# A change to a kernel

A Trainium2 kernel in raw Bass. Each change is traced through the code before it is run; then its result is given, and at the end why.

## The inputs

From the reference program:

~~~python
kernel_name = 'mk_sandwich_d2_jaxref_r8_d471f6'
~~~

The reference program's inputs, by name, type and shape:

~~~text
L0_attn_x: float32 [2, 1024, 128]
L0_attn_Wq: float32 [128, 128]
L0_attn_Wk: float32 [128, 128]
L0_attn_Wv: float32 [128, 128]
L0_attn_Wproj: float32 [128, 128]
L0_attn_bproj: float32 [128]
L0_attn_Wpre: float32 [128, 128]
L0_attn_bpre: float32 [128]
L0_attn_pi: float32 [1]
L0_ffn_router_weight: float32 [8, 128]
L0_ffn_ff_pre_act_weight: float32 [8, 512, 128]
L0_ffn_gate_weight: float32 [8, 512, 128]
L0_ffn_ff_post_act_weight: float32 [8, 128, 512]
L1_attn_Wq: float32 [128, 128]
L1_attn_Wk: float32 [32, 128]
L1_attn_Wv: float32 [32, 128]
L1_attn_Wo: float32 [128, 128]
L1_attn_E: float32 [255, 8]
L1_ffn_fc1_A: float32 [32, 128, 64]
L1_ffn_fc1_B: float32 [32, 64, 512]
L1_ffn_fc2_A: float32 [32, 512, 64]
L1_ffn_fc2_B: float32 [32, 64, 128]
L1_ffn_fc1_logits: float32 [32]
L1_ffn_fc2_logits: float32 [32]
~~~

## The kernel

This version passes the check below. Parts that the changes do not touch are left out, as marked.

~~~python
from contextlib import ExitStack, contextmanager
import concourse.bass as bass
from concourse import mybir
from concourse.alu_op_type import AluOpType as ALU
P = 128
B, N, C = 2, 1024, 128
TOK = B * N
NT = TOK // P
QT_N = N // P
H, DH = 16, 8
SPLIT = 3
KR = SPLIT * SPLIT * DH
E, DFF, TOPK = 8, 512, 2
CAP = -(-5 * TOK * TOPK // (4 * E))
FT = DFF // P
CH = 512
NCH = TOK // CH
TC = CH // P
EPS_LN = 1e-5
# ... lines 20 to 22 left out
XC = C + E + 1
BAND = 512
REL = 3 * P
GKV = 4
# ... lines 27 to 32 left out
U32 = mybir.dt.uint32
ACT = mybir.ActivationFunctionType
AX = mybir.AxisListType.X
SCORE_SCALE = DH ** -0.5
class Chain:
    def __init__(self, eng, sem):
        self.eng, self.sem, self.n = eng, sem, 0
    def __call__(self, ins):
        self.n += 1
        ins.then_inc(self.sem, 1)
        self.eng.wait_ge(self.sem, self.n)
class Phase:
    def __init__(self, nc, tag):
        self.nc, self.tag, self.ctx, self.sems = nc, tag, ExitStack(), []
    def sb(self, name, shape, dt=F32):
        return self.ctx.enter_context(self.nc.sbuf_tensor(f"{self.tag}_{name}", shape, dt))
    def pb(self, name, shape, dt=F32):
        return self.ctx.enter_context(self.nc.psum_tensor(f"{self.tag}_{name}", shape, dt))
    def sem(self, name):
        s = self.nc.alloc_semaphore(f"{self.tag}_{name}")
        self.sems.append(s)
        return s
@contextmanager
def phase(nc, tag):
    ph = Phase(nc, tag)
    yield ph
    nc.clear_and_free_semaphores(ph.sems)
    nc.all_engine_barrier()
    ph.ctx.close()
def spread(ap, shape):
    return ap.to_broadcast(shape)
def layer_norm(nc, tag, src, dst=None, add_to=None):
    with phase(nc, tag) as ph:
        normed = ph.sb("normed", [P, NT, C]) if dst is None else dst
        stats, agg = ph.sb("stats", [P, NT, 6]), ph.sb("agg", [P, NT, 2])
        var, rstd = ph.sb("var", [P, NT]), ph.sb("rstd", [P, NT])
        s_var, s_std, s_own = ph.sem("var"), ph.sem("std"), ph.sem("own")
        with nc.Block() as block:
            @block.vector
            def _(dve):
                own = Chain(dve, s_own)
                for t in range(NT):
                    last = nc.vector.bn_stats(stats[:, t, :], src[:, t, :])
                own(last)
                for t in range(NT):
                    last = nc.vector.bn_aggr(agg[:, t, :], stats[:, t, :])
                own(last)
                nc.vector.tensor_scalar(var[:], agg[:, :, 1], EPS_LN, None, ALU.add).then_inc(s_var, 1)
                dve.wait_ge(s_std, 1)
                own(nc.vector.reciprocal(rstd[:], var[:]))
                for t in range(NT):
                    last = nc.vector.tensor_scalar(normed[:, t, :], src[:, t, :], agg[:, t, 0:1], rstd[:, t:t + 1],
                                                   ALU.subtract, ALU.mult)
                own(last)
                if add_to is not None:
                    own(nc.vector.tensor_tensor(add_to[:], add_to[:], normed[:], ALU.add))
            @block.scalar
            def _(act):
                act.wait_ge(s_var, 1)
                nc.scalar.activation(var[:], var[:], ACT.Sqrt).then_inc(s_std, 1)
def query_rows(eng, QT, qd, j, hs):
    src = qd.rearrange("i (d h) n -> (i d) (h n)", d=DH)[:, hs.start * N:hs.stop * N]
    return eng.dma_start(QT[j * SPLIT * DH:(j + 1) * SPLIT * DH, hs, :].rearrange("p h n -> p (h n)"), src)
def key_rows(eng, KT, kd, j, i, vs, nv):
    src = kd[j, 0:nv * DH, :].rearrange("(d v) n -> d (v n)", d=DH)[:, vs.start * N:vs.stop * N]
    r = (j * SPLIT + i) * DH
    return eng.dma_start(KT[r:r + DH, vs, :].rearrange("p v n -> p (v n)"), src)
def project(nc, tag, b, xn, wq, wk, wv, QT, KT, V, idf, qd, kd, s_near, s_rest, scale, far=None, pre=None, logits=None,
# ... lines 101 to 105 left out
    HN = N // 2
    with phase(nc, tag) as ph:
# ... lines 108 to 111 left out
        psT = ph.pb("psT", [P, 2, HN])
# ... lines 113 to 115 left out
        (s_t, s_xT, s_q, s_k, s_v, s_pm, s_pre, s_l, s_even, s_odd, s_one) = (
            ph.sem(n) for n in "t xT q k v pm pre l even odd one".split())
# ... lines 118 to 198 left out
            def _(pool):
                nc.gpsimd.memset(V[:, :, :, DH:DH + 1], 1.0).then_inc(s_one, 1)
                pool.wait_ge(s_one, 1)
# ... lines 202 to 229 left out
def attend_quads(nc, tag, b, QT, KT, V, L, attn, con, s_near, s_rest):
# ... lines 231 to 233 left out
    idf, fold = con["idf"], con["fold4"]
    with phase(nc, tag) as ph:
# ... lines 236 to 243 left out
        psT = ph.pb("psT", [P, 2, N // 2])
        psO = ph.pb("psO", [P, GRP * P])
        psF = ph.pb("psF", [P, GRP, P])
        (s_s, s_z, s_sub, s_t, s_exp, s_pv, s_vh, s_os, s_f, s_rz, s_div, s_clear) = (
            ph.sem(n) for n in "s z sub t exp pv vh os f rz div clear".split())
# ... lines 249 to 340 left out
            def _(pool):
                nc.gpsimd.memset(Vh[:], 0.0).then_inc(s_clear, 1)
                pool.wait_ge(s_clear, 1)
                def quad(hq, first=False):
                    for i in range(NTILE):
                        j = i % J
                        pool.wait_ge(s_z, hq * NTILE + (i + 1))
                        nc.gpsimd.tensor_tensor(touch[:, 2, j:j + 1], m[:, j:j + 1], m[:, j:j + 1], ALU.add)
                        nc.gpsimd.tensor_scalar(Z[:, j, :], Z[:, j, :], -1.0, m[:, j:j + 1], ALU.mult, ALU.add).then_inc(s_sub, 1)
                        if i == 4:
                            if not first:
                                pool.wait_ge(s_pv, hq * QT_N)
                                nc.gpsimd.tensor_tensor(touch[:, 1, 0:1], Vh[:, 0, 0, 31:32], Vh[:, 0, 0, 31:32], ALU.add)
                            nc.gpsimd.tensor_copy(Vh[:, :, :, 0:W], V[:, :, bass.ds(hq * J, J), :]).then_inc(s_vh, 1)
                quad(0, first=True)
                with pool.Fori(1, QUADS) as hq:
                    quad(hq)
# ... lines 358 to 381 left out
def attend_direct(nc, tag, QT, KT, V, attn, con, EBT, scratch, qd, kd, s_near, s_rest, s_parts):
# ... lines 383 to 387 left out
    ZR, AR, PR, RR = 3, 8, 6, 3
    idf, idb, fold = con["idf"], con["idb"], con["fold4"]
    lo = lambda qt: max(qt - 1, 0) * P
    hi = lambda qt: min(qt + 2, QT_N) * P
    band = lambda qt: [kt for kt in range(QT_N) if lo(qt) <= kt * P < hi(qt)]
# ... lines 393 to 405 left out
    with phase(nc, tag) as ph:
# ... lines 407 to 420 left out
        psT = ph.pb("psT", [P, RR, J * P])
        psO = ph.pb("psO", [P, GRP * P])
        (s_rel, s_rows, s_s, s_h, s_m, s_sub, s_mp, s_mt, s_me, s_u, s_exp, s_pv, s_os, s_f, s_rz, s_div, s_clear, s_vh, s_small) = (
            ph.sem(n) for n in "rel rows s h m sub mp mt me u exp pv os f rz div clear vh small".split())
# ... lines 425 to 428 left out
        with nc.Block() as block:
            @block.tensor
            def _(pe):
                held = {}
                def take(n, user):
                    kind, count = held.get(n % RR, ("", 0))
# ... lines 435 to 631 left out
            def _(sp):
# ... lines 633 to 635 left out
                def store(u):
# ... lines 637 to 640 left out
                def fetch(u):
# ... lines 642 to 645 left out
                    src = scratch[u % QT_N]
# ... lines 647 to 653 left out
                for G in range(-3, GROUPS):
                    for j in range(J):
# ... lines 656 to 658 left out
                        if j == 3 and 4 <= G < 4 + NQ:
                            n = G - 4
                            if n == 0:
                                sp.wait_ge(s_parts, 16 * 2 * SPLIT)
                            query_rows(sp, QT[:, 1], qd[1], n // 4, slice(n % 4 * J, (n % 4 + 1) * J)).then_inc(s_load, 16)
                        if j == 3 and 4 + NQ <= G < 4 + NQ + NK:
                            n = G - 4 - NQ
                            key_rows(sp, KT[:, 1], kd[1], n // SPLIT, n % SPLIT, slice(0, 2 * GKV), 2 * GKV).then_inc(s_load, 16)
                        if u < TILES:
                            store(u)
                        if 1 <= u < TILES + 1:
                            fetch(u - 1)
                for i in range(AR):
# ... lines 672 to 748 stand in the diff
        p, w, sel, key = (ph.sb(n, full) for n in "p w sel key".split())
        cand, pick = ph.sb("cand", full), ph.sb("pick", [P, TOPK, NT, E])
        r, r2 = ph.sb("r", [P, NT]), ph.sb("r2", [P, NT])
        wide = ph.sb("wide", [P, NT, E, HI])
        col, junk = ph.sb("col", [P, TOK]), ph.sb("junk", [P, TOK])
        ok, thr, cnt, hot, lo, unit, step, tmp = (ph.sb(n, [P, 1]) for n in "ok thr cnt hot lo unit step tmp".split())
# ... lines 755 to 760 left out
        idx = ph.sb("idx", [P, TOPK, NT], U32)
# ... lines 762 to 774 left out
        psO = ph.pb("psO", [P, 1024])
        wideT = (psA[:, 0:512], psA[:, 512:1024], psP[:, 0, :], psP[:, 1, :])
        psN = psG[:, 0, 0:P]
        psC, psR = psG[:, 1, 0:P], psG[:, 1, P:3 * P].rearrange("p (a k) -> p a k", a=2)
        psK = psG[:, 0, P:3 * P].rearrange("p (a k) -> p a k", a=2)
        ps1, ps2 = psO[:, 0:512], psO[:, 512:1024].rearrange("p (f c) -> p f c", c=C)
# ... lines 781 to 787 stand in the diff
        rev, jfac, onehot0, blk, sub, ones, sel16 = (con[n] for n in "rev jfac j blk below ones sel16".split())
        idf, dump, slot0, again = con["idf"], con["dump"], con["slot0"], con["again"]
        STAGES = 8
        ph.sems.append(s_init)
        kw = xr[:, :, C:C + E]
        units = [(f, half) for f in range(FT) for half in range(2)]
        NU = len(units)
        with nc.Block() as block:
            @block.sync
            def _(sp):
                def weights(e):
                    s = e % 2
                    sp.dma_start(WP[:, s, :], wp[e]).then_inc(s_w[s], 16)
                    sp.dma_start(WG[:, s, :], wg[e]).then_inc(s_w[s], 16)
                    sp.dma_start(WO[:, s], wo[e].rearrange("(f p) h -> p f h", p=P)).then_inc(s_w[s], 16)
                def rows(e):
                    sp.dma_start(xe[:, e % 3], xin[e * CAP:(e + 1) * CAP].rearrange("(p j) c -> p j c", j=SLOTS)).then_inc(s_xe[e % 3], 16)
                sp.dma_start(lr[:], logit_rows).then_inc(s_l, 16)
                sp.dma_start(la[:], logit_all).then_inc(s_l, 16)
                for dst, sem, src in ((A1, s_a1, primitives[0]), (B2, s_b2, primitives[3]), (B1, s_b1, primitives[1]), (A2, s_a2, primitives[2])):
                    sp.dma_start(dst[:], src.rearrange("(k p) n -> p k n", p=P)).then_inc(sem, 16)
                weights(0)
                weights(1)
                sp.wait_ge(s_out, TOPK * NT * 16)
                for e in range(3):
                    rows(e)
                for e in range(2, E):
                    sp.wait_ge(s_o, e - 1)
                    weights(e)
                    if e + 1 < E:
# ... lines 818 to 825 stand in the diff
                own = Chain(dve, s_own)
                ew = lambda a: spread(a[:].unsqueeze(2), full)
                own(v.reduce_max(r[:], logits[:], AX))
                v.tensor_tensor(p[:], logits[:], ew(r), ALU.subtract).then_inc(s_arg, 1)
                dve.wait_ge(s_exp, 1)
                own(v.reduce_sum(r[:], p[:], AX))
# ... lines 832 to 934 left out
                def scale(e):
# ... lines 936 to 952 left out
            def _(act):
# ... lines 954 to 958 left out
                def turn(e):
                    act.wait_ge(s_t, e + 1)
                    if e >= 2:
                        act.wait_ge(s_pg, NU * (e - 1))
                    nc.scalar.activation(he[:, e % 2, :], psA[:, 0:CAP], ACT.Copy).then_inc(s_h, 1)
# ... lines 964 to 974 left out
            def _(pe):
# ... lines 976 to 1009 left out
                def turn(e):
                    pe.wait_ge(s_xe[e % 3], 16 * (e // 3 + 1))
                    if e:
                        pe.wait_ge(s_h, e)
                    for j in range(SLOTS):
                        last = nc.tensor.transpose(psA[:, j * P:(j + 1) * P], xe[:, e % 3, j, 0:C], idf[:])
                    last.then_inc(s_t, 1)
# ... lines 1017 to 1044 left out
            def _(pool):
                g = nc.gpsimd
                pool.wait_ge(s_init, 32)
                for k in range(TOPK):
                    pool.wait_ge(s_idx, k + 1)
                    for t in range(NT):
                        g.indirect_dma_start(out=xin[:], out_offset=bass.IndirectOffsetOnAxis(ap=idx[:, k, t:t + 1], axis=0),
                                             in_=xr[:, t, :], in_offset=None).then_inc(s_out, 16)
                for e in range(E):
                    pool.wait_ge(s_oe, e + 1)
                    if e:
                        pool.wait_ge(s_add, SLOTS * 16 * e)
                    for j in range(SLOTS):
                        ids = xe[:, e % 3, j, XC - 1:XC].bitcast(U32)
# ... lines 1059 to 1103 stand in the diff
    sb = lambda name, shape, dt=F32: keep.enter_context(nc.sbuf_tensor(name, shape, dt))
    scratch = nc.dram_tensor("relative_rows", (QT_N, P, BAND), F32, kind="Internal").ap()
    qd = nc.dram_tensor("query_parts", (B, SPLIT, P, N), BF16, kind="Internal").ap()
# ... lines 1107 to 1113 stand in the diff
    cf = sb("cf", [P, 3 + E + E + DH + 1])
    place, placei, again = sb("place", [P, 1 + E]), sb("placei", [P, 1 + E], U32), sb("again", [P, E, NT])
    fold4 = sb("fold4", [P, 4 * (DH + 1)])
    con = {"idf": idf, "idb": idb, "fold4": fold4, "blk": blk, "below": below, "ones": ones, "j": cf[:, 0:1], "jfac": cf[:, 1:3],
           "rev": cf[:, 3:3 + E], "sel16": cf[:, 3 + E:3 + 2 * E],
           "fold": cf[:, 3 + 2 * E:3 + 2 * E + DH + 1],
           "dump": place[:, 0:1], "slot0": place[:, 1:1 + E], "again": again}
    xin = nc.dram_tensor("expert_rows", (E * CAP + P, XC), F32, kind="Internal").ap()
# ... lines 1122 to 1128 stand in the diff
            @block.sync
            def _(sp):
                sp.dma_start(X[:], x_rows).then_inc(s_x, 16)
                sp.dma_start(cf[:], con_f).then_inc(s_x, 16)
                sp.dma_start(rt[:], router).then_inc(s_x, 16)
                sp.wait_ge(s_x, 48)
            @block.vector
            def _(dve):
                v = nc.vector
                v.memset(fold4[:], 0.0).then_inc(s_fold, 1)
                dve.wait_ge(s_fold, 1)
                dve.wait_ge(s_x, 48)
                for j in range(4):
                    v.tensor_copy(fold4[32 * j:32 * j + 32, j * (DH + 1):(j + 1) * (DH + 1)], con["fold"][32 * j:32 * j + 32, :]).then_inc(s_fold, 1)
                dve.wait_ge(s_fold, 5)
# ... lines 1144 to 1175 left out
    with phase(nc, "a0") as ph:
        xn = ph.sb("xn", [P, NT, C])
        w, wp, wo = ph.sb("w", [P, 3 * C]), ph.sb("wp", [P, C]), ph.sb("wo", [P, C])
        bp, bo, npi = ph.sb("bp", [P, 1]), ph.sb("bo", [P, C]), ph.sb("npi", [P, 1])
        s_in, s_pi = ph.sem("in"), ph.sem("pi")
        with nc.Block() as block:
            @block.sync
            def _(sp):
                for dst, src in ((w, wqkv0), (wp, wpre), (wo, wproj), (bp, bpre), (bo, bproj), (npi, pi)):
                    sp.dma_start(dst[:], src).then_inc(s_in, 16)
                sp.dma_start(xin[0:E * CAP].rearrange("(e p j) c -> p e (j c)", e=E, j=SLOTS),
                             spread(zp[:].rearrange("p j c -> p (j c)").unsqueeze(1), [P, E, SLOTS * XC])).then_inc(s_init, 16)
                sp.dma_start(ydr.rearrange("(a p) c -> p a c", p=P), spread(zp[:, 0:1, 0:C], [P, (TOK + CAP) // P, C])).then_inc(s_init, 16)
                sp.wait_ge(s_in, 96)
            @block.vector
            def _(dve):
                dve.wait_ge(s_in, 96)
                nc.vector.tensor_scalar(npi[:], npi[:], -(C ** -0.5), None, ALU.mult).then_inc(s_pi, 1)
                dve.wait_ge(s_pi, 1)
        layer_norm(nc, "n0", X, dst=xn)
        for b in range(B):
            with phase(nc, f"a0b{b}") as pb_:
                QT, KT = pb_.sb("QT", [P, H, N], BF16), pb_.sb("KT", [P, H, N], BF16)
                V = pb_.sb("V", [P, QT_N, H, DH + 1])
                L = pb_.sb("L", [P, QT_N, N])
                preT = pb_.sb("preT", [P, N])
# ... lines 1202 to 1268 stand in the diff
            qp, kp = pb_.sb("qp", [P, SPLIT, N], BF16), pb_.sb("kp", [P, SPLIT, N], BF16)
            s_near, s_rest, s_parts = pb_.sem("near"), pb_.sem("rest"), pb_.sem("parts")
            wv = w[:, C + GKV * DH:C + 2 * GKV * DH]
            project(nc, "p10", 0, xn, w[:, 0:C], wk2[:], wv, QT[:, 0], KT[:, 0], V[:, 0], idf, qd[0], kd[0], s_near, s_rest, SCORE_SCALE, far=kb)
# ... lines 1273 to 1293 stand in the diff
    import concourse.bacc as bacc
    from concourse.bass_utils import run_bass_kernel_spmd as run
    a = {k: np.asarray(v) for k, v in inputs.items()}
    heads = a["L1_attn_E"].shape[1]
    rel = a["L1_attn_E"]
    last = rel.shape[0] - 1
    band = rel[np.clip(255 - np.arange(BAND), -(last // 2), last // 2) + last // 2]
    groups = a["L1_attn_Wk"].shape[0] // heads
    far = np.concatenate([np.tile(rel[last], groups), np.tile(rel[0], groups)])
# ... lines 1303 to 1334 left out
    for name, v in ins.items():
        v = np.ascontiguousarray(v)
        arrays[f"in_{name}"] = v
        args.append(nc.dram_tensor(f"in_{name}", v.shape, mybir.dt.from_np(v.dtype), kind="ExternalInput").ap())
    args.append(nc.dram_tensor("out_x", (TOK, C), F32, kind="ExternalOutput").ap())
# ... lines 1340 to 1342 left out
~~~

## The check

Each version is built for the chip and then run in the instruction-level simulator with its race detector on. The run must end, and the outputs must be finite and agree with the reference within bounds. A version can fail by a data race, a semaphore race, a deadlock, NaN or inf, wrong values, a read of memory that it has not written, or a refusal by the build. The simulator fills memory that was never written with NaN and refuses most reads of bytes that still belong to an earlier tile.

## Change 1, to the kernel above

~~~diff
--- before.py
+++ after.py
@@ -672,77 +672,7 @@
                     sp.wait_ge(s_bias[i], 16 * (TILES // AR))
                 for i in range(2):
                     sp.wait_ge(s_md[i], 48 * (GROUPS // 2))
-def output_projection(nc, tag, attn, w, y, idf, residual=None, bias=None):
-    with phase(nc, tag) as ph:
-        aT = ph.sb("aT", [P, 2, CH])
-        psT = ph.pb("psT", [P, 2, CH])
-        psY = ph.pb("psY", [P, 2, TC, C])
-        s_t, s_aT, s_y, s_out, s_own = (ph.sem(n) for n in "t aT y out own".split())
-        with nc.Block() as block:
-            @block.tensor
-            def _(pe):
-                for g in range(NCH + 1):
-                    if g < NCH:
-                        for t in range(TC):
-                            last = nc.tensor.transpose(psT[:, g % 2, t * P:(t + 1) * P], attn[:, g * TC + t, :], idf[:])
-                        last.then_inc(s_t, 1)
-                    if g:
-                        pe.wait_ge(s_aT, g)
-                        if g >= 3:
-                            pe.wait_ge(s_out, g - 2)
-                        for t in range(TC):
-                            last = nc.tensor.matmul(psY[:, (g - 1) % 2, t, :], aT[:, (g - 1) % 2, t * P:(t + 1) * P], w[:],
-                                                    start=True, stop=True)
-                        last.then_inc(s_y, 1)
-            @block.scalar
-            def _(act):
-                for g in range(NCH):
-                    act.wait_ge(s_t, g + 1)
-                    if g >= 2:
-                        act.wait_ge(s_y, g - 1)
-                    nc.scalar.activation(aT[:, g % 2, :], psT[:, g % 2, :], ACT.Copy).then_inc(s_aT, 1)
-            @block.vector
-            def _(dve):
-                own = Chain(dve, s_own)
-                if bias is not None:
-                    own(nc.vector.tensor_tensor(residual[:], residual[:], spread(bias[:].unsqueeze(1), [P, NT, C]), ALU.add))
-                for g in range(NCH):
-                    dve.wait_ge(s_y, g + 1)
-                    out = y[:, g * TC:(g + 1) * TC, :]
-                    if residual is None:
-                        nc.vector.tensor_copy(out, psY[:, g % 2]).then_inc(s_out, 1)
-                    else:
-                        nc.vector.tensor_tensor(out, psY[:, g % 2], residual[:, g * TC:(g + 1) * TC, :], ALU.add).then_inc(s_out, 1)
-def to_columns(nc, tag, xn, hT, idf, router=None, logits=None):
-    with phase(nc, tag) as ph:
-        psT = ph.pb("psT", [P, 2, CH])
-        psL = ph.pb("psL", [P, NT, E])
-        s_t, s_h, s_l, s_done = (ph.sem(n) for n in "t h l done".split())
-        with nc.Block() as block:
-            @block.tensor
-            def _(pe):
-                for g in range(NCH):
-                    if g >= 2:
-                        pe.wait_ge(s_h, g - 1)
-                    for t in range(TC):
-                        last = nc.tensor.transpose(psT[:, g % 2, t * P:(t + 1) * P], xn[:, g * TC + t, :], idf[:])
-                    last.then_inc(s_t, 1)
-                if router is not None:
-                    pe.wait_ge(s_h, NCH)
-                    for t in range(NT):
-                        last = nc.tensor.matmul(psL[:, t, :], hT[:, t * P:(t + 1) * P], router[:], start=True, stop=True)
-                    last.then_inc(s_l, 1)
-            @block.scalar
-            def _(act):
-                for g in range(NCH):
-                    act.wait_ge(s_t, g + 1)
-                    nc.scalar.activation(hT[:, g * CH:(g + 1) * CH], psT[:, g % 2, :], ACT.Copy).then_inc(s_h, 1)
-            if router is not None:
-                @block.vector
-                def _(dve):
-                    dve.wait_ge(s_l, 1)
-                    nc.vector.tensor_copy(logits[:], psL[:]).then_inc(s_done, 1)
-def sparse_experts(nc, tag, logits, xr, y, con, wp, wg, wo, W1, W2, primitives, logit_rows, logit_all, xin, ydr, s_init):
+def sparse_experts(nc, tag, logits, xr, y, con, wp, wg, wo, W1, W2, primitives, logit_rows, logit_all, xin, ydr, s_init, s_y):
     full = [P, NT, E]
     flat = "p t e -> p (t e)"
     with phase(nc, tag) as ph:
@@ -781,7 +711,7 @@
         (s_own, s_exp, s_arg, s_wide, s_col, s_ok, s_n, s_thr, s_cmp, s_pre, s_kept, s_place) = (
             ph.sem(n) for n in "own exp arg wide col ok n thr cmp pre kept place".split())
         s_l, s_larg, s_lexp, s_sc, s_mm, s_w12 = (ph.sem(n) for n in "l larg lexp sc mm w12".split())
-        s_idx, s_out, s_y = (ph.sem(n) for n in "idx out yl".split())
+        s_idx, s_out = (ph.sem(n) for n in "idx out".split())
         s_w = [ph.sem("w0"), ph.sem("w1")]
         s_xe = [ph.sem(f"xe{i}") for i in range(3)]
         s_t, s_h, s_pg, s_sg, s_ye, s_o, s_oe, s_add = (ph.sem(n) for n in "t h pg sg ye o oe add".split())
@@ -818,8 +748,8 @@
                         sp.wait_ge(s_add, SLOTS * 16 * (e - 1))
                         rows(e + 1)
                 sp.wait_ge(s_add, SLOTS * 16 * E)
-                sp.dma_start(y[:], ydr[0:TOK].rearrange("(t p) c -> p t c", p=P)).then_inc(s_y, 16)
-                sp.wait_ge(s_y, 16)
+                for c in range(NCH):
+                    sp.dma_start(y[:, c * TC:(c + 1) * TC, :], ydr[c * CH:(c + 1) * CH].rearrange("(t p) c -> p t c", p=P)).then_inc(s_y[c], 16)
             @block.vector
             def _(dve):
                 v = nc.vector
@@ -1059,45 +989,376 @@
                         g.indirect_dma_start(out=ydr[:], out_offset=bass.IndirectOffsetOnAxis(ap=ids, axis=0),
                                              in_=oe[:, e % 2, j, :], in_offset=None, compute_op=ALU.add).then_inc(s_add, 16)
                 pool.wait_ge(s_add, SLOTS * 16 * E)
-def feed_forward(nc, tag, hT, W1, W2, y):
+def moments(nc, own, tiles, stats, agg, sc):
+    for i, t in enumerate(tiles):
+        last = nc.vector.bn_stats(stats[:, i, :], t)
+    own(last)
+    for i in range(len(tiles)):
+        last = nc.vector.bn_aggr(agg[:, i, :], stats[:, i, :])
+    own(last)
+    return nc.vector.tensor_scalar(sc[:, 0, :], agg[:, :, 1], EPS_LN, None, ALU.add)
+def scales(nc, own, agg, sc):
+    own(nc.vector.reciprocal(sc[:, 0, :], sc[:, 0, :]))
+    return nc.vector.scalar_tensor_tensor(out=sc[:, 1, :], in0=agg[:, :, 0], scalar=-1.0, in1=sc[:, 0, :], op0=ALU.mult, op1=ALU.mult)
+def centre(nc, own, w, mean):
+    own(nc.vector.reduce_sum(mean[:], w[:], AX))
+    own(nc.vector.tensor_scalar(mean[:], mean[:], 1.0 / C, None, ALU.mult))
+    many = mean[:].unsqueeze(2) if len(w.shape) == 3 else mean[:]
+    return nc.vector.tensor_tensor(w[:], w[:], spread(many, list(w.shape)), ALU.subtract)
+def middle(nc, tag, attn, wo, bo, xn, X, xr, hT, rt, logits, idf):
     with phase(nc, tag) as ph:
-        g = ph.sb("g", [P, 2, FT, CH])
-        psH = ph.pb("psH", [P, 2, CH])
-        psY = ph.pb("psY", [P, 2, TC, C])
-        s_h, s_g, s_y, s_out = (ph.sem(n) for n in "h g y out".split())
+        aT = ph.sb("aT", [P, 2, CH])
+        stats, agg = ph.sb("stats", [P, 2, NCH, TC, 6]), ph.sb("agg", [P, 2, NCH, TC, 2])
+        sc = ph.sb("sc", [P, 2, NCH, 2, TC])
+        mean = ph.sb("mean", [P, 1])
+        psT, psR, psL = ph.pb("psT", [P, 2, CH]), ph.pb("psR", [P, NCH, TC, C]), ph.pb("psL", [P, NT, E])
+        (s_w, s_bo, s_xb, s_xc, s_t, s_aT, s_y, s_ax, s_sx, s_nx, s_xt, s_hT, s_l, s_own, s_ids) = (
+            ph.sem(n) for n in "w bo xb xc t aT y ax sx nx xt hT l own ids".split())
+        s_m, s_r = [ph.sem(f"m{k}") for k in range(2)], [ph.sem(f"r{k}") for k in range(2)]
+        tiles = lambda c: slice(c * TC, (c + 1) * TC)
         with nc.Block() as block:
             @block.tensor
             def _(pe):
-                for c in range(NCH + 1):
-                    if c < NCH:
-                        for f in range(FT):
-                            k = c * FT + f
-                            if k >= 2:
-                                pe.wait_ge(s_g, k - 1)
-                            nc.tensor.matmul(psH[:, f % 2, :], W1[:, f * P:(f + 1) * P], hT[:, c * CH:(c + 1) * CH],
-                                             start=True, stop=True).then_inc(s_h, 1)
+                def turn(c):
+                    if c >= 2:
+                        pe.wait_ge(s_aT, c - 1)
+                    for t in range(TC):
+                        last = nc.tensor.transpose(psT[:, c % 2, t * P:(t + 1) * P], attn[:, c * TC + t, :], idf[:])
+                    last.then_inc(s_t, 1)
+                def project_out(c):
+                    pe.wait_ge(s_w, 1)
+                    pe.wait_ge(s_aT, c + 1)
+                    if c < 2:
+                        pe.wait_ge(s_xb, c + 1)
+                    else:
+                        pe.wait_ge(s_xc, c - 1)
+                    for t in range(TC):
+                        nc.tensor.matmul(psR[:, c, t, :], aT[:, c % 2, t * P:(t + 1) * P], wo[:], start=True, stop=False)
+                        last = nc.tensor.matmul(psR[:, c, t, :], idf[:], xn[:, c * TC + t, :], start=False, stop=True)
+                    last.then_inc(s_y, 1)
+                def columns(c):
+                    pe.wait_ge(s_nx, c + 1)
+                    if c < 2:
+                        pe.wait_ge(s_aT, c + 3)
+                    else:
+                        pe.wait_ge(s_hT, c - 1)
+                    for t in range(TC):
+                        last = nc.tensor.transpose(psT[:, c % 2, t * P:(t + 1) * P], xr[:, c * TC + t, 0:C], idf[:])
+                    last.then_inc(s_xt, 1)
+                def route(c):
+                    pe.wait_ge(s_hT, c + 1)
+                    for t in range(c * TC, (c + 1) * TC):
+                        last = nc.tensor.matmul(psL[:, t, :], hT[:, t * P:(t + 1) * P], rt[:], start=True, stop=True)
+                    last.then_inc(s_l, 1)
+                turn(0)
+                turn(1)
+                project_out(0)
+                turn(2)
+                project_out(1)
+                turn(3)
+                project_out(2)
+                project_out(3)
+                for c in range(NCH):
+                    columns(c)
                     if c:
-                        pe.wait_ge(s_g, c * FT)
-                        if c >= 3:
-                            pe.wait_ge(s_out, c - 2)
-                        for t in range(TC):
-                            for f in range(FT):
-                                last = nc.tensor.matmul(psY[:, (c - 1) % 2, t, :], g[:, (c - 1) % 2, f, t * P:(t + 1) * P], W2[:, f, :],
-                                                        start=f == 0, stop=f == FT - 1)
-                        last.then_inc(s_y, 1)
+                        route(c - 1)
+                route(NCH - 1)
             @block.scalar
             def _(act):
-                for c in range(NCH):
+                a = nc.scalar.activation
+                def evict(c):
+                    act.wait_ge(s_t, c + 1)
                     if c >= 2:
                         act.wait_ge(s_y, c - 1)
-                    for f in range(FT):
-                        act.wait_ge(s_h, c * FT + f + 1)
-                        nc.scalar.activation(g[:, c % 2, f, :], psH[:, f % 2, :], ACT.Gelu_apprx_tanh).then_inc(s_g, 1)
+                    a(aT[:, c % 2, :], psT[:, c % 2, :], ACT.Copy).then_inc(s_aT, 1)
+                def root(c, k):
+                    act.wait_ge(s_m[k], c + 1)
+                    a(sc[:, k, c, 0, :], sc[:, k, c, 0, :], ACT.Sqrt).then_inc(s_r[k], 1)
+                def normal_x(c):
+                    root(c, 1)
+                    act.wait_ge(s_sx, c + 1)
+                    for t in range(TC):
+                        last = a(xr[:, c * TC + t, 0:C], X[:, c * TC + t, :], ACT.Identity, scale=sc[:, 1, c, 0, t:t + 1], bias=sc[:, 1, c, 1, t:t + 1])
+                    last.then_inc(s_nx, 1)
+                def to_columns(c):
+                    act.wait_ge(s_xt, c + 1)
+                    a(hT[:, c * CH:(c + 1) * CH], psT[:, c % 2, :], ACT.Copy).then_inc(s_hT, 1)
+                for c in range(NCH):
+                    evict(c)
+                for c in range(NCH):
+                    root(c, 0)
+                    normal_x(c)
+                    to_columns(c)
             @block.vector
             def _(dve):
+                own = Chain(dve, s_own)
+                def measure(c, k, src, ready):
+                    dve.wait_ge(ready, c + 1)
+                    moments(nc, own, [src[:, t, :] for t in range(TC)], stats[:, k, c], agg[:, k, c], sc[:, k, c]).then_inc(s_m[k], 1)
+                    dve.wait_ge(s_r[k], c + 1)
+                centre(nc, own, wo, mean).then_inc(s_w, 1)
+                dve.wait_ge(s_w, 1)
+                centre(nc, own, bo, mean).then_inc(s_bo, 1)
+                dve.wait_ge(s_bo, 1)
+                for c in range(2):
+                    nc.vector.tensor_tensor(xn[:, tiles(c), :], xn[:, tiles(c), :], spread(bo[:].unsqueeze(1), [P, TC, C]), ALU.add).then_inc(s_xb, 1)
                 for c in range(NCH):
-                    dve.wait_ge(s_y, c + 1)
-                    nc.vector.tensor_copy(y[:, c * TC:(c + 1) * TC, :], psY[:, c % 2]).then_inc(s_out, 1)
+                    measure(c, 0, psR[:, c], s_y)
+                    own(nc.vector.reciprocal(sc[:, 0, c, 0, :], sc[:, 0, c, 0, :]))
+                    for t in range(TC):
+                        last = nc.vector.scalar_tensor_tensor(out=X[:, c * TC + t, :], in0=psR[:, c, t, :], scalar=sc[:, 0, c, 0, t:t + 1],
+                                                              in1=X[:, c * TC + t, :], op0=ALU.mult, op1=ALU.add)
+                    last.then_inc(s_ax, 1)
+                    measure(c, 1, X[:, tiles(c), :], s_ax)
+                    scales(nc, own, agg[:, 1, c], sc[:, 1, c]).then_inc(s_sx, 1)
+                dve.wait_ge(s_l, NCH)
+                own(nc.vector.tensor_copy(logits[:], psL[:]))
+            @block.gpsimd
+            def _(pool):
+                nc.gpsimd.iota(xr[:].bitcast(U32)[:, :, XC - 1], [[P, NT]], base=0, channel_multiplier=1).then_inc(s_ids, 1)
+                pool.wait_ge(s_bo, 1)
+                for c in range(2, NCH):
+                    nc.gpsimd.tensor_tensor(xn[:, tiles(c), :], xn[:, tiles(c), :], spread(bo[:].unsqueeze(1), [P, TC, C]), ALU.add).then_inc(s_xc, 1)
+                pool.wait_ge(s_ids, 1)
+def finish(nc, tag, attn, wo, X, hT, W1, W2, out_rows, idf):
+    with phase(nc, tag) as ph:
+        aT, xn = ph.sb("aT", [P, 2, CH]), ph.sb("xn", [P, 2, TC, C])
+        g = ph.sb("g", [P, 2, FT, CH])
+        stats, agg = ph.sb("stats", [P, 3, NCH, TC, 6]), ph.sb("agg", [P, 3, NCH, TC, 2])
+        sc = ph.sb("sc", [P, 3, NCH, 2, TC])
+        mean, means = ph.sb("mean", [P, 1]), ph.sb("means", [P, FT])
+        psT, psH, psR = ph.pb("psT", [P, 2, CH]), ph.pb("psH", [P, 2, CH]), ph.pb("psR", [P, NCH, TC, C])
+        (s_w, s_w2, s_t, s_aT, s_y, s_ax, s_sx, s_nx, s_xt, s_hT, s_h, s_g, s_z, s_az, s_own, s_out) = (
+            ph.sem(n) for n in "w w2 t aT y ax sx nx xt hT h g z az own out".split())
+        s_m, s_r = [ph.sem(f"m{k}") for k in range(3)], [ph.sem(f"r{k}") for k in range(3)]
+        tiles = lambda c: slice(c * TC, (c + 1) * TC)
+        with nc.Block() as block:
+            @block.tensor
+            def _(pe):
+                def turn(c):
+                    if c >= 2:
+                        pe.wait_ge(s_aT, c - 1)
+                    for t in range(TC):
+                        last = nc.tensor.transpose(psT[:, c % 2, t * P:(t + 1) * P], attn[:, c * TC + t, :], idf[:])
+                    last.then_inc(s_t, 1)
+                def project_out(c):
+                    pe.wait_ge(s_w, 1)
+                    pe.wait_ge(s_aT, c + 1)
+                    for t in range(TC):
+                        last = nc.tensor.matmul(psR[:, c, t, :], aT[:, c % 2, t * P:(t + 1) * P], wo[:], start=True, stop=True)
+                    last.then_inc(s_y, 1)
+                def columns(c):
+                    pe.wait_ge(s_nx, c + 1)
+                    if c < 2:
+                        pe.wait_ge(s_aT, c + 3)
+                    else:
+                        pe.wait_ge(s_hT, c - 1)
+                    for t in range(TC):
+                        last = nc.tensor.transpose(psT[:, c % 2, t * P:(t + 1) * P], xn[:, c % 2, t, :], idf[:])
+                    last.then_inc(s_xt, 1)
+                def hidden(c, f):
+                    k = c * FT + f
+                    if f == 0:
+                        pe.wait_ge(s_hT, c + 1)
+                    if k >= 2:
+                        pe.wait_ge(s_g, k - 1)
+                    nc.tensor.matmul(psH[:, k % 2, :], W1[:, f * P:(f + 1) * P], hT[:, c * CH:(c + 1) * CH], start=True, stop=True).then_inc(s_h, 1)
+                def down(c):
+                    pe.wait_ge(s_w2, 1)
+                    pe.wait_ge(s_g, (c + 1) * FT)
+                    for t in range(TC):
+                        for f in range(FT):
+                            last = nc.tensor.matmul(psR[:, c, t, :], g[:, c % 2, f, t * P:(t + 1) * P], W2[:, f, :],
+                                                    start=f == 0, stop=f == FT - 1)
+                    last.then_inc(s_z, 1)
+                turn(0)
+                turn(1)
+                project_out(0)
+                turn(2)
+                project_out(1)
+                turn(3)
+                project_out(2)
+                project_out(3)
+                columns(0)
+                hidden(0, 0)
+                hidden(0, 1)
+                for c in range(NCH):
+                    if c + 1 < NCH:
+                        columns(c + 1)
+                    hidden(c, 2)
+                    hidden(c, 3)
+                    if c + 1 < NCH:
+                        hidden(c + 1, 0)
+                        hidden(c + 1, 1)
+                    down(c)
+            @block.scalar
+            def _(act):
+                a = nc.scalar.activation
+                def evict(c):
+                    act.wait_ge(s_t, c + 1)
+                    if c >= 2:
+                        act.wait_ge(s_y, c - 1)
+                    a(aT[:, c % 2, :], psT[:, c % 2, :], ACT.Copy).then_inc(s_aT, 1)
+                def root(c, k):
+                    act.wait_ge(s_m[k], c + 1)
+                    a(sc[:, k, c, 0, :], sc[:, k, c, 0, :], ACT.Sqrt).then_inc(s_r[k], 1)
+                def normal_x(c):
+                    root(c, 1)
+                    act.wait_ge(s_sx, c + 1)
+                    if c >= 2:
+                        act.wait_ge(s_xt, c - 1)
+                    for t in range(TC):
+                        last = a(xn[:, c % 2, t, :], X[:, c * TC + t, :], ACT.Identity, scale=sc[:, 1, c, 0, t:t + 1], bias=sc[:, 1, c, 1, t:t + 1])
+                    last.then_inc(s_nx, 1)
+                def to_columns(c):
+                    act.wait_ge(s_xt, c + 1)
+                    a(hT[:, c * CH:(c + 1) * CH], psT[:, c % 2, :], ACT.Copy).then_inc(s_hT, 1)
+                def gelu(c, f):
+                    k = c * FT + f
+                    if c >= 2 and f == 0:
+                        act.wait_ge(s_z, c - 1)
+                    act.wait_ge(s_h, k + 1)
+                    a(g[:, c % 2, f, :], psH[:, k % 2, :], ACT.Gelu_apprx_tanh).then_inc(s_g, 1)
+                for c in range(NCH):
+                    evict(c)
+                for c in range(2):
+                    root(c, 0)
+                    normal_x(c)
+                    if c == 0:
+                        to_columns(0)
+                gelu(0, 0)
+                gelu(0, 1)
+                to_columns(1)
+                gelu(0, 2)
+                gelu(0, 3)
+                for c in range(2, NCH):
+                    root(c, 0)
+                    normal_x(c)
+                for c in range(1, NCH):
+                    gelu(c, 0)
+                    gelu(c, 1)
+                    if c + 1 < NCH:
+                        to_columns(c + 1)
+                    gelu(c, 2)
+                    gelu(c, 3)
+                for c in range(NCH):
+                    root(c, 2)
+            @block.vector
+            def _(dve):
+                own = Chain(dve, s_own)
+                def measure(c, k, src, ready):
+                    dve.wait_ge(ready, c + 1)
+                    moments(nc, own, [src[:, t, :] for t in range(TC)], stats[:, k, c], agg[:, k, c], sc[:, k, c]).then_inc(s_m[k], 1)
+                def add_normed(c, k, done):
+                    dve.wait_ge(s_r[k], c + 1)
+                    own(nc.vector.reciprocal(sc[:, k, c, 0, :], sc[:, k, c, 0, :]))
+                    for t in range(TC):
+                        last = nc.vector.scalar_tensor_tensor(out=X[:, c * TC + t, :], in0=psR[:, c, t, :], scalar=sc[:, k, c, 0, t:t + 1],
+                                                              in1=X[:, c * TC + t, :], op0=ALU.mult, op1=ALU.add)
+                    last.then_inc(done, 1)
+                centre(nc, own, wo, mean).then_inc(s_w, 1)
+                centre(nc, own, W2, means).then_inc(s_w2, 1)
+                for c in range(NCH):
+                    measure(c, 0, psR[:, c], s_y)
+                    add_normed(c, 0, s_ax)
+                    measure(c, 1, X[:, tiles(c), :], s_ax)
+                    dve.wait_ge(s_r[1], c + 1)
+                    scales(nc, own, agg[:, 1, c], sc[:, 1, c]).then_inc(s_sx, 1)
+                for c in range(NCH):
+                    measure(c, 2, psR[:, c], s_z)
+                    if c:
+                        add_normed(c - 1, 2, s_az)
+                add_normed(NCH - 1, 2, s_az)
+            @block.sync
+            def _(sp):
+                for c in range(NCH):
+                    sp.wait_ge(s_az, c + 1)
+                    sp.dma_start(out_rows[:, tiles(c), :], X[:, tiles(c), :]).then_inc(s_out, 16)
+                sp.wait_ge(s_out, 16 * NCH)
+def between(nc, tag, y, X, xn, ydr, s_y, w, wo, wk2, kb, EBT, wqkv1, wo1, far, band, scratch, zp, idb):
+    BT = BAND // P
+    with phase(nc, tag) as ph:
+        ph.sems += s_y
+        stats, agg = ph.sb("stats", [P, 2, NCH, TC, 6]), ph.sb("agg", [P, 2, NCH, TC, 2])
+        sc = ph.sb("sc", [P, 2, NCH, 2, TC])
+        eb, ef = ph.sb("eb", [P, BT, DH]), ph.sb("ef", [P, DH])
+        ebp, ebx = ph.sb("ebp", [P, SPLIT, BT, DH], BF16), ph.sb("ebx", [P, BT, SPLIT, SPLIT, DH], BF16)
+        psB = ph.pb("psB", [P, BT, P], BF16)
+        s_in, s_x, s_eb, s_sy, s_ny, s_ax, s_sx, s_nx, s_own = (ph.sem(n) for n in "in x eb sy ny ax sx nx own".split())
+        s_m, s_r = [ph.sem(f"m{k}") for k in range(2)], [ph.sem(f"r{k}") for k in range(2)]
+        tiles = lambda c: slice(c * TC, (c + 1) * TC)
+        with nc.Block() as block:
+            @block.sync
+            def _(sp):
+                for dst, src in ((eb[:], band.rearrange("(t p) d -> p t d", p=P)), (w[:], wqkv1), (wo[:], wo1),
+                                 (ef[:], far[:, GKV * DH:GKV * DH + DH]),
+                                 (scratch.rearrange("q p c -> p q c")[:, :, REL:BAND], spread(zp[:, 0:1, 0:BAND - REL], [P, QT_N, BAND - REL]))):
+                    sp.dma_start(dst, src).then_inc(s_in, 16)
+                for k in range(GKV):
+                    sp.dma_start(kb[k * 2 * DH:(k + 1) * 2 * DH, :], far[0, :].rearrange("(a g d) -> g a d", a=2, d=DH)[k].unsqueeze(2)).then_inc(s_in, 16)
+                sp.wait_ge(s_in, 16 * 9)
+            @block.vector
+            def _(dve):
+                v = nc.vector
+                own = Chain(dve, s_own)
+                def measure(c, k, src, ready, count, done):
+                    dve.wait_ge(ready, count)
+                    moments(nc, own, [src[:, t, :] for t in range(TC)], stats[:, k, c], agg[:, k, c], sc[:, k, c]).then_inc(s_m[k], 1)
+                    dve.wait_ge(s_r[k], c + 1)
+                    scales(nc, own, agg[:, k, c], sc[:, k, c]).then_inc(done, 1)
+                on_y = lambda c: measure(c, 0, y[:, tiles(c), :], s_y[c], 16, s_sy)
+                on_x = lambda c: measure(c, 1, X[:, tiles(c), :], s_ax, c + 1, s_sx)
+                on_y(0)
+                on_y(1)
+                for c in range(2, NCH):
+                    on_x(c - 2)
+                    on_y(c)
+                on_x(NCH - 2)
+                dve.wait_ge(s_in, 16 * 9)
+                own(v.tensor_tensor(eb[:], eb[:], spread(ef[:].unsqueeze(1), [P, BT, DH]), ALU.subtract))
+                own(v.tensor_copy(wk2[:].rearrange("p (g a d) -> p g a d", a=2, d=DH),
+                                  spread(w[:, C:C + GKV * DH].rearrange("p (g d) -> p g d", d=DH).unsqueeze(2), [P, GKV, 2, DH])))
+                on_x(NCH - 1)
+                for i in range(SPLIT):
+                    own(v.tensor_copy(ebp[:, i], eb[:]))
+                    if i < SPLIT - 1:
+                        own(v.tensor_tensor(eb[:], eb[:], ebp[:, i], ALU.subtract))
+                for j in range(SPLIT):
+                    last = v.tensor_copy(ebx[:, :, j], spread(ebp[:, j].unsqueeze(2), [P, BT, SPLIT, DH]))
+                last.then_inc(s_x, 1)
+                dve.wait_ge(s_eb, 1)
+                own(v.tensor_copy(EBT[0:KR, :], psB[0:KR].rearrange("p t k -> p (t k)")))
+            @block.tensor
+            def _(pe):
+                pe.wait_ge(s_x, 1)
+                for t in range(BT):
+                    last = nc.tensor.transpose(psB[0:KR, t, :], ebx[:, t].rearrange("p i j d -> p (i j d)"), idb[:])
+                last.then_inc(s_eb, 1)
+            @block.scalar
+            def _(act):
+                a = nc.scalar.activation
+                def normal(c, k, out, src, ready, done):
+                    act.wait_ge(s_m[k], c + 1)
+                    a(sc[:, k, c, 0, :], sc[:, k, c, 0, :], ACT.Sqrt).then_inc(s_r[k], 1)
+                    act.wait_ge(ready, c + 1)
+                    for t in range(c * TC, (c + 1) * TC):
+                        last = a(out[:, t, :], src[:, t, :], ACT.Identity, scale=sc[:, k, c, 0, t - c * TC:t - c * TC + 1],
+                                 bias=sc[:, k, c, 1, t - c * TC:t - c * TC + 1])
+                    last.then_inc(done, 1)
+                on_y = lambda c: normal(c, 0, y, y, s_sy, s_ny)
+                on_x = lambda c: normal(c, 1, xn, X, s_sx, s_nx)
+                on_y(0)
+                on_y(1)
+                for c in range(2, NCH):
+                    on_x(c - 2)
+                    on_y(c)
+                on_x(NCH - 2)
+                on_x(NCH - 1)
+            @block.gpsimd
+            def _(pool):
+                for c in range(NCH):
+                    pool.wait_ge(s_ny, c + 1)
+                    nc.gpsimd.tensor_tensor(X[:, tiles(c), :], X[:, tiles(c), :], y[:, tiles(c), :], ALU.add).then_inc(s_ax, 1)
 def sandwich(nc: bass.Bass, x, wqkv0, wpre, bpre, wproj, bproj, pi, router, moe_pre, moe_gate, moe_post,
              wqkv1, wo1, far, band, a1, b1, a2, b2, logit_rows, logit_all, con_f, out):
     keep = ExitStack()
@@ -1107,7 +1368,8 @@
     kd = nc.dram_tensor("key_parts", (B, SPLIT, P, N), BF16, kind="Internal").ap()
     x_rows = x.rearrange("(t p) c -> p t c", p=P)
     out_rows = out.rearrange("(t p) c -> p t c", p=P)
-    X, y, hT = sb("X", [P, NT, C]), sb("y", [P, NT, C]), sb("hT", [P, TOK])
+    X, xr, hT = sb("X", [P, NT, C]), sb("xr", [P, NT, XC]), sb("hT", [P, TOK])
+    y, logits = xr[:, :, 0:C], sb("logits", [P, NT, E])
     W1, W2 = sb("W1", [P, DFF]), sb("W2", [P, FT, C])
     idf, idb = sb("idf", [P, P]), sb("idb", [P, P], BF16)
     blk, below, ones = sb("blk", [P, P]), sb("below", [P, P], BF16), sb("ones", [P, P], BF16)
@@ -1122,7 +1384,7 @@
     ydr = nc.dram_tensor("token_sums", (TOK + CAP, C), F32, kind="Internal").ap()
     zp = sb("zp", [P, SLOTS, XC])
     rt = sb("rt", [P, E])
-    s_init = nc.alloc_semaphore("init")
+    s_init, s_y = nc.alloc_semaphore("init"), [nc.alloc_semaphore(f"sums{c}") for c in range(NCH)]
     with phase(nc, "load") as ph:
         s_x, s_c, s_id, s_fold = ph.sem("x"), ph.sem("c"), ph.sem("id"), ph.sem("fold")
         with nc.Block() as block:
@@ -1202,67 +1464,15 @@
                 s_near, s_rest = pb_.sem("near"), pb_.sem("rest")
                 project(nc, f"p0{b}", b, xn, w[:, 0:C], w[:, C:2 * C], w[:, 2 * C:3 * C], QT, KT, V, idf, qd[b], kd[b], s_near, s_rest, -SCORE_SCALE, pre=(wp, bp, preT), logits=(npi, L))
                 attend_quads(nc, f"t0{b}", b, QT, KT, V, L, y, con, s_near, s_rest)
-        output_projection(nc, "o0", y, wo, y, idf, residual=xn, bias=bo)
-        layer_norm(nc, "m0", y, add_to=X)
-    with phase(nc, "e") as ph:
-        xr = ph.sb("xr", [P, NT, XC])
-        xn = xr[:, :, 0:C]
-        logits = ph.sb("logits", [P, NT, E])
-        s_ids = ph.sem("ids")
-        with nc.Block() as block:
-            @block.gpsimd
-            def _(pool):
-                nc.gpsimd.iota(xr[:].bitcast(U32)[:, :, XC - 1], [[P, NT]], base=0, channel_multiplier=1).then_inc(s_ids, 1)
-                pool.wait_ge(s_ids, 1)
-        layer_norm(nc, "n1", X, dst=xn)
-        to_columns(nc, "c1", xn, hT, idf, router=rt, logits=logits)
-        sparse_experts(nc, "x1", logits, xr, y, con, moe_pre, moe_gate, moe_post, W1, W2, (a1, b1, a2, b2), logit_rows, logit_all,
-                       xin, ydr, s_init)
-        layer_norm(nc, "m1", y, add_to=X)
+        middle(nc, "o0", y, wo, bo, xn, X, xr, hT, rt, logits, idf)
+    sparse_experts(nc, "x1", logits, xr, y, con, moe_pre, moe_gate, moe_post, W1, W2, (a1, b1, a2, b2), logit_rows, logit_all,
+                   xin, ydr, s_init, s_y)
     with phase(nc, "a1") as ph:
         xn = hT[:].rearrange("p (t c) -> p t c", c=C)
         w, wo = ph.sb("w", [P, wqkv1.shape[1]]), ph.sb("wo", [P, C])
         wk2, kb = ph.sb("wk2", [P, 2 * GKV * DH]), ph.sb("kb", [P, 1])
-        eb, ef = ph.sb("eb", [P, BAND // P, DH]), ph.sb("ef", [P, DH])
-        ebp = ph.sb("ebp", [P, SPLIT, BAND // P, DH], BF16)
-        ebx = ph.sb("ebx", [P, BAND // P, SPLIT, SPLIT, DH], BF16)
         EBT = ph.sb("EBT", [P, BAND], BF16)
-        with phase(nc, "band") as pw:
-            psB = pw.pb("psB", [P, BAND // P, P], BF16)
-            s_in, s_own, s_x, s_t = (pw.sem(n) for n in "in own x t".split())
-            with nc.Block() as block:
-                @block.sync
-                def _(sp):
-                    for dst, src in ((eb[:], band.rearrange("(t p) d -> p t d", p=P)), (w[:], wqkv1), (wo[:], wo1),
-                                     (ef[:], far[:, GKV * DH:GKV * DH + DH]),
-                                     (scratch.rearrange("q p c -> p q c")[:, :, REL:BAND], spread(zp[:, 0:1, 0:BAND - REL], [P, QT_N, BAND - REL]))):
-                        sp.dma_start(dst, src).then_inc(s_in, 16)
-                    for k in range(GKV):
-                        sp.dma_start(kb[k * 2 * DH:(k + 1) * 2 * DH, :], far[0, :].rearrange("(a g d) -> g a d", a=2, d=DH)[k].unsqueeze(2)).then_inc(s_in, 16)
-                    sp.wait_ge(s_in, 16 * 9)
-                @block.vector
-                def _(dve):
-                    own = Chain(dve, s_own)
-                    dve.wait_ge(s_in, 16 * 9)
-                    own(nc.vector.tensor_tensor(eb[:], eb[:], spread(ef[:].unsqueeze(1), [P, BAND // P, DH]), ALU.subtract))
-                    own(nc.vector.tensor_copy(wk2[:].rearrange("p (g a d) -> p g a d", a=2, d=DH),
-                                              spread(w[:, C:C + GKV * DH].rearrange("p (g d) -> p g d", d=DH).unsqueeze(2), [P, GKV, 2, DH])))
-                    for i in range(SPLIT):
-                        own(nc.vector.tensor_copy(ebp[:, i], eb[:]))
-                        if i < SPLIT - 1:
-                            own(nc.vector.tensor_tensor(eb[:], eb[:], ebp[:, i], ALU.subtract))
-                    for j in range(SPLIT):
-                        last = nc.vector.tensor_copy(ebx[:, :, j], spread(ebp[:, j].unsqueeze(2), [P, BAND // P, SPLIT, DH]))
-                    last.then_inc(s_x, 1)
-                    dve.wait_ge(s_t, 1)
-                    own(nc.vector.tensor_copy(EBT[0:KR, :], psB[0:KR].rearrange("p t k -> p (t k)")))
-                @block.tensor
-                def _(pe):
-                    pe.wait_ge(s_x, 1)
-                    for t in range(BAND // P):
-                        last = nc.tensor.transpose(psB[0:KR, t, :], ebx[:, t].rearrange("p i j d -> p (i j d)"), idb[:])
-                    last.then_inc(s_t, 1)
-        layer_norm(nc, "n2", X, dst=xn)
+        between(nc, "m1", y, X, xn, ydr, s_y, w, wo, wk2, kb, EBT, wqkv1, wo1, far, band, scratch, zp, idb)
         with phase(nc, "a1b") as pb_:
             QT, KT = pb_.sb("QT", [P, B, H, N], BF16), pb_.sb("KT", [P, B, 2 * GKV, N], BF16)
             V = pb_.sb("V", [P, B, QT_N, GKV, DH + 1])
@@ -1273,21 +1483,7 @@
             project(nc, "p11", 1, xn, w[:, 0:C], wk2[:], wv, QT[:, 1], KT[:, 1], V[:, 1], idf, qd[1], kd[1], None, s_rest, SCORE_SCALE, far=kb,
                     s_parts=s_parts, parts=(qp, kp), earlier=(QT[:, 0], KT[:, 0], qd[0], kd[0]))
             attend_direct(nc, "t1", QT, KT, V, y, con, EBT, scratch, qd, kd, s_near, s_rest, s_parts)
-        output_projection(nc, "o1", y, wo, y, idf)
-        layer_norm(nc, "m2", y, add_to=X)
-    with phase(nc, "f") as ph:
-        xn = ph.sb("xn", [P, NT, C])
-        layer_norm(nc, "n3", X, dst=xn)
-        to_columns(nc, "c3", xn, hT, idf)
-        feed_forward(nc, "g3", hT, W1, W2, y)
-        layer_norm(nc, "m3", y, add_to=X)
-    with phase(nc, "store") as ph:
-        s_out = ph.sem("out")
-        with nc.Block() as block:
-            @block.sync
-            def _(sp):
-                sp.dma_start(out_rows, X[:]).then_inc(s_out, 16)
-                sp.wait_ge(s_out, 16)
+        finish(nc, "f", y, wo, X, hT, W1, W2, out_rows, idf)
     keep.close()
 def kernel(**inputs):
     import numpy as np
~~~

### Trace

1. The hunks in order:
 - `output_projection`, `to_columns` and `feed_forward` go. `sparse_experts` gains `s_y`, a list of four semaphores. Its final load of `y` becomes four DMAs with no wait.
 - New helpers: `moments`, `scales`, `centre`.
 - `middle` uses psT, psR and psL, writes `xr`, `X`, `hT`, `logits`, and centres `wo`, `bo`.
 - `finish` uses psT, psH and psR, and stores `X`.
 - `between` merges the band setup with two layer norms.
 - `y` becomes `xr[:, :, 0:C]`; `xr` and `logits` live in `keep`.
 - The top level calls the new phases.

2. Sizes: TOK=2048, NT=16, CH=512, NCH=4, TC=4, FT=4. In `middle`, psT takes 2 banks, psR 4 and psL (512 bytes) 1, so 7. In `finish`, psT 2, psH 2 and psR 4 make exactly 8. In `between`, psB is 1 KiB. PSUM fits.

3. SBUF: `keep` loses 8192 bytes of `y` and gains 16*137*4=8768 for `xr` and 512 for `logits`, net +1088. In a1 the band temporaries (128+32+192+576=928) are now freed before attention, leaving about +160 there. The attention totals rest on left-out lines, so no total can be formed.

4. Is the unwaited `y` load safe? It follows `sp.wait_ge(s_add, SLOTS * 16 * E)`, so all sums have landed. It overwrites `xr` columns 0..127, the source of the scatters; `sp.wait_ge(s_out, TOPK * NT * 16)` came earlier. Destination and `ydr` outlive the phase. Each chunk has its own semaphore, not in the phase's clear list, and `measure` waits `s_y[c]` for 16. Only `between` clears them, through `ph.sems += s_y`, after its Block. This matches the Trainium skill's DMA page: only the full 16 means landed, with one semaphore per in-flight transfer.

5. Does the aliasing in `middle` corrupt attention output? `normal_x(c)` writes `xr` tiles 4c..4c+3, which `turn(c)` read as `attn`. The path is `turn(c)` → s_t → evict → s_aT → `project_out(c)` → s_y → `measure(c, 0)` → later s_sx → `normal_x(c)`. The write comes later. `turn(3)` touches tiles 12..15 only. The iota writes column 136, outside both `y` and the weights columns.

6. `middle` on PE: `turn(2)` waits s_aT 1 and `turn(3)` waits 2. ACT `evict(2)` waits s_y 1, given by `project_out(0)`, which stands before `turn(2)`. `columns(0)` needs s_aT 3, meaning evict(2) left bank 0; `columns(1)` needs 4. `columns(2)` needs s_hT 1, `columns(3)` needs 2. No bank is shared by a writer and a reader at once.

7. Bias in `middle`: DVE gives s_xb 1 and 2 for c=0,1; Pool gives s_xc 1 and 2 for c=2,3. PE waits `c + 1` and `c - 1`, which match. Pool starts after s_bo. `mean` is reused only after `dve.wait_ge(s_w, 1)`. The accumulation pair is start=True then start=False on one tile t, immediately. The next tile's start clears the bank's bits, as the PSUM page of the Trainium skill says, but the earlier group is already finished, so no partial sum is lost.

8. Is dropping the mean right? `wo` rows and `bo` have their mean over C removed, and `xn` is an affine-free normalised row, so `psR` rows have mean about 0. Adding rstd*psR to X equals the old layer norm. In `finish`, `W2` is centred over its last axis, giving the same result for the down projection. `wo` of a1 is centred before its use by the s_w wait.

9. `middle` handshake: DVE `measure(0,0)` gives s_m[0]=1; ACT root gives s_r[0]=1; DVE updates X and measures it; ACT `root(0,1)`; DVE `scales`, s_sx=1; ACT writes xr, s_nx=1; PE columns(0), s_xt=1; ACT to_columns, s_hT=1. For c=1 the next root follows. PE: columns(1), route(0) needing s_hT 1. Last: route(3) needs s_hT 4, then DVE sees s_l 4. It ends.

10. `finish`, first trips: ACT issues `root(0,0)`, `normal_x(0)`, `to_columns(0)`, `root(1,0)`, `normal_x(1)`, gelu(0,0), gelu(0,1), `to_columns(1)`. PE issues columns(0), hidden 0 and 1, columns(1), hidden(0,2) needing s_g 1, hidden(0,3) needing 2, hidden(1,0) needing s_hT 2 and s_g 3. ACT reaches to_columns(1) after s_xt 2, which PE gives before hidden(0,2). No cycle.

11. Middle and last trips: ACT `normal_x(2)` waits s_xt 1 and `normal_x(3)` waits 2, both already issued. PE columns(2) needs s_nx 3. gelu(2,0) waits s_z 1 from down(0), gelu(3,0) waits s_z 2 from down(1), each issued earlier. hidden(3,3), k=15, waits s_g 14, which gelu(3,1) gives. Roots k=2 come after all gelus; DVE needs them only in `add_normed(c-1, 2)`.

12. Does `down(c)` overwrite psR before DVE has used it? down(c) waits s_g 4(c+1), which depends on s_hT, s_nx, s_sx and so on s_ax of c. The first reading is over. The final X update follows s_z, itself after ACT read X in `normal_x(c)`. The stores wait s_az c+1 and are all drained to 64.

13. `between`: DVE and ACT share the order y0, y1, x0, y2, x1, y3, x2, x3. DVE x0 waits s_ax 1, from Pool after s_ny 1, from ACT y0. ACT rewrites `y` in place only after s_sy, past the statistics. `xn` is `hT`, whose readers ended in `middle`. SP makes 5+4=9 DMAs; 144 matches `16 * 9`. The band chain keeps its s_x and s_eb waits.

14. Operands: ACT Identity takes [P,1] scale and bias from SBUF. The DVE fused op has one PSUM tensor and one SBUF tensor. Pool touches SBUF only. These are legal by the Trainium skill's engine rules.

15. Weighing: no fault follows from the printed lines. The riskiest new access is the `y` load outliving its phase, closed by `dve.wait_ge(ready, count)` on `s_y[c]` at 16. What remains is the small SBUF growth and how left-out attention code slices the strided `y`. The forecast is a pass.

Verdict before the run: it passes the check (chance of passing: 80 in 100).

### Result

The version passed the check. It also gave the right result on a Trainium2 chip.

## Why change 1 passed

A near version failed with a semaphore race:

~~~text
SemaphoreRace: DVE (I-10399) waits for semaphore $101 sums >= 16, which can be met by SP (I-8909) (incremented it to 16) and also by SP (I-8912) (incremented it to 64): on hardware the wait may pass after either.
~~~

From that version to this one:

~~~diff
--- before.py
+++ after.py
@@ -750,5 +750,5 @@
                 sp.wait_ge(s_add, SLOTS * 16 * E)
                 for c in range(NCH):
-                    sp.dma_start(y[:, c * TC:(c + 1) * TC, :], ydr[c * CH:(c + 1) * CH].rearrange("(t p) c -> p t c", p=P)).then_inc(s_y, 16)
+                    sp.dma_start(y[:, c * TC:(c + 1) * TC, :], ydr[c * CH:(c + 1) * CH].rearrange("(t p) c -> p t c", p=P)).then_inc(s_y[c], 16)
             @block.vector
             def _(dve):
@@ -1279,5 +1279,5 @@
     BT = BAND // P
     with phase(nc, tag) as ph:
-        ph.sems.append(s_y)
+        ph.sems += s_y
         stats, agg = ph.sb("stats", [P, 2, NCH, TC, 6]), ph.sb("agg", [P, 2, NCH, TC, 2])
         sc = ph.sb("sc", [P, 2, NCH, 2, TC])
@@ -1307,5 +1307,5 @@
                     dve.wait_ge(s_r[k], c + 1)
                     scales(nc, own, agg[:, k, c], sc[:, k, c]).then_inc(done, 1)
-                on_y = lambda c: measure(c, 0, y[:, tiles(c), :], s_y, 16 * (c + 1), s_sy)
+                on_y = lambda c: measure(c, 0, y[:, tiles(c), :], s_y[c], 16, s_sy)
                 on_x = lambda c: measure(c, 1, X[:, tiles(c), :], s_ax, c + 1, s_sx)
                 on_y(0)
@@ -1385,5 +1385,5 @@
     zp = sb("zp", [P, SLOTS, XC])
     rt = sb("rt", [P, E])
-    s_init, s_y = nc.alloc_semaphore("init"), nc.alloc_semaphore("sums")
+    s_init, s_y = nc.alloc_semaphore("init"), [nc.alloc_semaphore(f"sums{c}") for c in range(NCH)]
     with phase(nc, "load") as ph:
         s_x, s_c, s_id, s_fold = ph.sem("x"), ph.sem("c"), ph.sem("id"), ph.sem("fold")
~~~

The place most easily broken is the split reload of `y`. SP now issues four DMAs from `ydr` and `sparse_experts` ends without waiting for them; the first consumers are the `on_y` measurements in `between`. What keeps it right is `.then_inc(s_y[c], 16)` paired with `measure(c, 0, y[:, tiles(c), :], s_y[c], 16, s_sy)`: each semaphore has one DMA, so 16 can only mean that chunk has landed.

The near version put all four DMAs on one `s_y` and waited for `16 * (c + 1)`. Its message names the wait `sums >= 16`, met by I-8909 (to 16) or I-8912 (to 64), likely the loads for c=0 and c=3. The differing lines are this increment, this wait, the allocation and the clear list.

The deciding rule is in the message and the DMA skill page: a DMA's 16 increments come from engines finishing independently, so with several DMAs in flight on one semaphore a threshold may be filled by later ones. On a chip the shared form could have read stale rows of `y`; that was not run there. The four semaphores stay out of the list cleared when `sparse_experts` ends and are cleared by `ph.sems += s_y` after the Block of `between`, whose `on_y` calls wait for all four.

The trace in hindsight. Step 4 decided it: it pairs each chunk's DMA with its own semaphore, cites the full 16, and follows the clear to `between`. That is the very rule the near version broke.

One slip, in step 7: "Pool starts after s_bo". The `iota` precedes `pool.wait_ge(s_bo, 1)`; the bias additions follow it. The order claimed for the additions holds.

The recounts hold: +1088 bytes against 928 freed gives 160, 5+4=9 DMAs give 144, and hidden k=15 needs `s_g` 14. Steps 3 and 15 left the attention totals and the strided `y` inside left-out attention code open; the build and both runs settle them for this version.

To carry over. When one load is split into several DMAs in flight whose chunks are consumed separately, check that each chunk's wait is on a semaphore that no DMA outside the wait's count increments, unless that increment is ordered after the wait or after the increments the wait counts. If the wait moves to a later phase, check also that the semaphore is cleared only after that phase's waits.
